# A change to a kernel

A Trainium2 kernel in raw Bass for eight cores. Each change is traced through the code before it is run; then its result is given, and at the end why.

## The inputs

From the reference program:

~~~python
kernel_name = 'mk_perceiver_d1_seqx_r4_063c63'
~~~

The reference program's inputs, by name, type and shape, before any split over the cores:

~~~text
x: float32 [4, 256, 256]
ctx_1024: float32 [4, 4096, 256]
mask_BxS2_bf0: bool [4, 4096]
L0_xattn_Wq: float32 [256, 256]
L0_xattn_bq: float32 [256]
L0_xattn_Wkv: float32 [256, 512]
L0_xattn_bkv: float32 [512]
L0_xattn_Wout: float32 [256, 256]
L0_xattn_bout: float32 [256]
L0_attn_Wq: float32 [256, 256]
L0_attn_Wk: float32 [256, 256]
L0_attn_Wv: float32 [256, 256]
L0_attn_Wo: float32 [256, 256]
L0_attn_W_gamma: float32 [16]
L0_attn_b_gamma: float32 [16]
L0_attn_W_lambda: float32 [16]
L0_attn_b_lambda: float32 [16]
L0_ffn_gate_w: float32 [8, 256]
L0_ffn_wg: float32 [8, 128, 256]
L0_ffn_wu: float32 [8, 128, 256]
L0_ffn_wd: float32 [8, 256, 128]
L0_ffn_sg: float32 [128, 256]
L0_ffn_su: float32 [128, 256]
L0_ffn_sd: float32 [256, 128]
~~~

## The kernel

This version passes the check below. Parts that the changes do not touch are left out, as marked.

~~~python
from contextlib import ExitStack
import numpy as np
import concourse.bass as bass
import concourse.mybir as mybir
F32 = mybir.dt.float32
F32R = mybir.dt.float32r
BF16 = mybir.dt.bfloat16
U8 = mybir.dt.uint8
ALU = mybir.AluOpType
ACT = mybir.ActivationFunctionType
AX = mybir.AxisListType
CORES = 8
P = 128
B, T, D = 4, 256, 256
S = 4096
H, HD = 16, 16
NC = D // P
NQ = T // P
OWN = 1
CH = 512
NCH = S // CH
KT = S // P
HP = P // HD
PAIRS = H // 2
HALF = S // 2
STEPS_PAIR = 16
STEPS = PAIRS * STEPS_PAIR
BLOCKS = 2 * NQ * NCH
ROW = 64
AUX = 3
USED = AUX + 3 * HD
K_PARTS = (0, 0, 1)
Q_PARTS = (0, 1, 0)
SLOTS = 6
PROBS = 4
RAW = 2
PARTS = 4
LAG = 2
LOWS = 4
SCALE = HD ** -0.5
LN_EPS = 1e-5
NORM_EPS2 = 1e-24
E, F = 8, 128
GROUPS = E // 2
HPB = 4
KS = D + H
SPLIT_PASSES = [(w, t, c) for c in range(NC) for w, t in ((0, 0), (0, 1), (1, 0))]
FIRST_PIECES = [(0, 0, 2), (0, 2, 4), (1, 0, 4), (0, 4, 6), (0, 6, 7), (0, 7, 8), (1, 4, 6), (1, 6, 8)]
CB = 2 * NQ
BEHIND_KEYS = {(6, 0): 1, (6, 1): 1}
WOVEN = 2
TRAIL = {(6, 0): 2, (6, 1): 2, (7, 0): 2}
PRE_UNITS = 2 * (NCH - 3) * WOVEN + sum(BEHIND_KEYS.values()) + sum(TRAIL.values())
LOOP = (
    "WsSSWSsPSWSsPPWSSsPPWSsPPWSsPSWSsPPWSSsPWSPsSWSPsX",
    "WPsSSWPPSsWSPPsSWSPPSWsSPPWSSTPWSsPPWSSsPPWSsPSWSPsX",
    "WPsSSWPPsSWPPsSWSPsSWSsPPWSSsPPWSTPSWSsPPWSSsPPWSsSPWX",
    "sPSWSsPPSWSsPPWSPsSWSPPSWsSPPSWSsPPSWSsPPWSSTPWSsPX",
    "WPsSSWPPsSWPPsSWSsPSWSsPPSWSsPPWSSsPPWSTSPWSsPSWSPsX",
    "WPPSSWsPPSWSsPPSWsSPPWSSsPPWSTSPWSsPSWPSsSWPPPWSsSPWX",
    "sPSWSsPPSWSsPPWSSsPWSsPSWSsPPWSsPPSWSsPPWSsSPWSPPSDX",
    "PTSSPPSDSPPSTSDSPPPSSPPSOSPPSSPPSUSSPPPPP",
)
def make_units():
    units, order = [], []
    first = [p * BLOCKS + b for p, c0, c1 in FIRST_PIECES for b in range(CB * c0, CB * c1)]
    for g in first[0:2 * PRE_UNITS:2]:
        units.append((g, 2))
    left = first[2 * PRE_UNITS:] + list(range(2 * BLOCKS, PAIRS * BLOCKS))
    assert left == list(range(left[0], PAIRS * BLOCKS))
    at, count = left[0], {k: 0 for k in "SPTXDOU"}
    for what in "".join(LOOP):
        if what in "Ws":
            n = 2 if what == "W" and at + 1 < PAIRS * BLOCKS else 1
            order.append(("unit", len(units)))
            units.append((at, n))
            at += n
            continue
        if what == "T":
            order.append(("unit", len(units)))
            units.append(("turn", count["T"]))
        else:
            order.append((what, count[what]))
        count[what] += 1
    assert at == PAIRS * BLOCKS and count == {"S": STEPS, "P": STEPS, "T": PAIRS - 1, "X": PAIRS - 1, "D": 3, "O": 1, "U": 1}
    return units, order
UNITS, ORDER = make_units()
LAST_UNIT = {p: max(n for n, u in enumerate(UNITS) if u[0] != "turn" and u[0] // BLOCKS <= p < (u[0] + u[1]) / BLOCKS) for p in range(PAIRS)}
LAST_BLOCKS = LAST_UNIT[PAIRS - 1]
TURN_UNIT = {u[1]: n for n, u in enumerate(UNITS) if u[0] == "turn"}
PIECE_START = {p * BLOCKS + CB * c0: f"piece{p}_{c0}" for p, c0, _ in FIRST_PIECES}
WARM = {"first": 26, "acc": 3, "x1": 2, "x1T": 2, "gates": 9, "scan": 1, "mix": 4, "ln3": 7, "copy": 3}
def build(nc, x, ctxT_in, mask, carry_in, Wq, Wk, Wv, Wout, wlast_in, cols_in, rows_all, AqT, AkT, AvT, AoT, gateT, guT, downT, out):
    with ExitStack() as top:
        sems = {}
        def sem(name):
            if name not in sems:
                sems[name] = top.enter_context(nc.semaphore(name))
            return sems[name]
        def sb(name, shape, dt=F32, scope=top):
            return scope.enter_context(nc.sbuf_tensor(name, shape, dt))
        ps = top.enter_context(nc.psum_tensor("ps", [P, 8, 512], F32))
        q_parts = nc.dram_tensor("q_parts", (2, D, T), F32)
        x_sb = sb("x_sb", [P, NQ, D])
        ident = sb("ident", [P, P])
        identb = sb("identb", [P, P], BF16)
        stats = sb("stats", [P, NQ, 6])
        mv = sb("mv", [P, NQ, 2])
        veps = sb("veps", [P, NQ])
        rstd = sb("rstd", [P, NQ])
        newt = sb("newt", [P, NQ])
        mhalf = sb("mhalf", [P, NQ])
        cols = sb("cols", [P, 2 * NC + 3])
        bk_col, bq_col = cols[:, 0:NC], cols[:, NC:2 * NC]
        half_rows, not_first = cols[:, 2 * NC:2 * NC + 2], cols[:, 2 * NC + 2:2 * NC + 3]
        zerob = sb("zerob", [P, P], BF16)
        scratch = ExitStack()
        q_high = sb("q_high", [P, NC, T], F32R, scope=scratch)
        scratch.close()
        o_un = sb("o_un", [P, 512])[:, 0:(H - 2) * NQ * (HD + 1)].rearrange("p (h q c) -> p h q c", h=H - 2, q=NQ)
        carry = sb("carry", [H, 1])
        bc = sb("bc", [P, 2 * D + 4 * H])
        bv_bc, bout_bc = bc[:, 0:D], bc[:, D:2 * D]
        gl_bc = bc[:, 2 * D:2 * D + 4 * H].rearrange("p (i h) -> p i h", i=4)
        scrap = sb("scrap", [P, 1])
        scratch = ExitStack()
        sxn = sb("sxn", [P, NQ, D], scope=scratch)
        scratch.close()
        wout_sb = sb("wout_sb", [P, NC, D])
        scratch = ExitStack()
        q_low = sb("q_low", [P, NC, T], F32R, scope=scratch)
        scratch.close()
        accS = sb("accS", [P, T])
        mean_of = sb("mean_of", [P, P])
        sb("behind_q_low", [P, P])
        region = ExitStack()
        ctx_high = [sb(f"ctx_high{i}", [P, NC, CH], F32R, scope=region) for i in range(PARTS)]
        ctx_low = [sb(f"ctx_low{i}", [P, NC, CH], F32R, scope=region) for i in range(PARTS)]
        region.close()
        late = ExitStack()
        third = [sb(f"kslot{4 + i}", [P, HALF], F32R, scope=late) for i in range(2)]
        aqT = sb("aqT", [P, NC, D], scope=late)
        akx = sb("akx", [P, NC, KS], scope=late)
        avT = sb("avT", [P, NC, D], scope=late)
        aoT = sb("aoT", [P, NC, D], scope=late)
        starts = sb("starts", [P, HPB, P], scope=late)
        block_mask = sb("block_mask", [P, HP, HD], scope=late)
        spread = sb("spread", [H, H, HD], scope=late)
        wlast = sb("wlast", [P, 2, D + 2], scope=late)
        late.close()
        sb("region", [P, 2 * PARTS * NC * CH])
        keys = ExitStack()
        kp0 = sb("kp0", [P, 2, S], F32R, scope=keys)
        keys.close()
        last = ExitStack()
        gu = sb("gu", [P, NC, GROUPS * 512 + 256], scope=last)
        wd = sb("wd", [P, E + 1, D], scope=last)
        ao_pad = sb("ao_pad", [P, HPB, D], scope=last)
        gT = sb("gT", [P, NC, E], scope=last)
        lower = sb("lower", [P, E, E], scope=last)
        zeros = sb("zeros", [H, P], scope=last)
        last.close()
        sb("keys", [P, 2 * S])
        loop = ExitStack()
        scratch = ExitStack()
        wk = [sb(f"wk_{n}", [P, NC, D], F32R, scope=scratch) for n in ("high", "low")]
        wv = [sb(f"wv_{n}", [P, NC, D], F32R, scope=scratch) for n in ("high", "low")]
        scratch.close()
        late_p = [sb(f"pT{i}", [P, 4, T], scope=loop) for i in range(2, PROBS)]
        mask_u8 = sb("mask_u8", [KT, P], U8, scope=loop)
        mrow = sb("mrow", [KT, P], scope=loop)
        kslot0 = sb("kslot0", [P, HALF], F32R, scope=loop)
        scratch = ExitStack()
        wk_sb = sb("wk_sb", [P, NC, D], scope=scratch)
        wv_sb = sb("wv_sb", [P, NC, D], scope=scratch)
        wq_sb = sb("wq_sb", [P, NC, D], scope=scratch)
        sxnT = sb("sxnT", [P, NC, T], scope=scratch)
        scratch.close()
        kslot1 = sb("kslot1", [P, HALF], F32R, scope=loop)
        kslot2 = sb("kslot2", [P, HALF], F32R, scope=loop)
        kslot3 = sb("kslot3", [P, HALF], F32R, scope=loop)
        kslot = [kslot0, kslot1, kslot2, kslot3, *third]
        qall = sb("qall", [P, PAIRS, T], F32R, scope=loop)
        pm = sb("pm", [P, PAIRS * BLOCKS], scope=loop)
        nm = sb("nm", [P, 2, 2 * NQ], scope=loop)
        mt = sb("mt", [P, 2, NQ, P], scope=loop)
        raw = ExitStack()
        ctx_raw = [sb(f"ctx_raw{i}", [P, NC, CH], scope=raw) for i in range(RAW)]
        raw.close()
        pT = [sb(f"pT{i}", [P, 4, T], scope=loop) for i in range(2)] + late_p
        keys = ExitStack()
        kp1 = sb("kp1", [P, 2, S], F32R, scope=keys)
        keys.close()
        ahead_of = ExitStack()
        on = sb("on", [P, NQ, D], scope=ahead_of)
        onT = sb("onT", [P, NC, T], scope=ahead_of)
        rden = sb("rden", [P, NQ, H - 2], scope=ahead_of)
        ahead_of.close()
        sb("keys1", [P, 2 * S], scope=loop)
        kp = [kp0, kp1]
        vall = sb("vall", [P, H, KT, HD + 1], scope=loop)
        loop.close()
        rec = ExitStack()
        rlast = sb("rlast", [P, NQ, 2], scope=rec)
        x1T = sb("x1T", [P, NC, T], scope=rec)
# ... lines 206 to 239 left out
        out_sb = sb("out_sb", [P, D], scope=rec)
        rec.close()
        block = top.enter_context(nc.Block())
        NCK = 2 * NCH
        FILL = 16 * 2 * len(K_PARTS)
        LATE = (8 + HPB) * 16
        Q_ROWS = 16 * 2 * len(Q_PARTS)
        def key_bank(c):
            return 4 if c == 1 else 2
        def unit_bank(n):
            if n < PRE_UNITS:
                return 6 if n % 2 else 4
            return 6 if UNITS[n][0] == "turn" or UNITS[n][1] == 1 and n != LAST_BLOCKS else 4
        def score_bank(s):
            return 2 - 2 * (s % 2)
        def read_ahead(n):
            return max(m for m in range(n) if unit_bank(m) == unit_bank(n)) + 1
        def half_slot(pair, half):
            return (2 * pair + half) % SLOTS
        def low_done(c):
            return (sem("ctx_low_first"), c + 1) if c < LOWS else (sem("ctx_low_rest"), c - LOWS + 1)
        def query_rows(a, r, part):
            row = ROW * a + AUX + HD * r
            return qall[row:row + HD, 2:PAIRS, :].bitcast(F32), q_parts[part].rearrange("(c a e) t -> a e c t", a=2, e=HD)[a][:, 2:PAIRS, :]
        def own_rows(pair, a, r):
            head, row = HD * (2 * pair + a), ROW * a + AUX + HD * r
            return qall[row:row + HD, pair, :].bitcast(F32), (q_high, q_low)[Q_PARTS[r]][head:head + HD, 0, :].bitcast(F32)
        @block.sync
        def _(sp):
            def second_rows():
                sp.wait_ge(sem("q_high"), 1)
                sp.wait_ge(sem("q_low"), 1)
                for a in range(2):
                    for r in range(len(Q_PARTS)):
                        sp.dma_start(*own_rows(1, a, r)).then_inc(sem("q_rows1"), 16)
            def load_chunk(c):
                if c >= RAW:
                    sp.wait_ge(*low_done(c - RAW))
                sp.dma_start(ctx_raw[c % RAW][:, :, :], ctxT_in[c]).then_inc(sem(f"ctx_loaded{c % RAW}"), 16)
            def key_rows(pair, dst, dst_lo, lo, hi, done):
                g, p0 = divmod(2 * pair, HP)
                for a in range(2):
                    for r, part in enumerate(K_PARTS):
                        row = ROW * a + AUX + HD * r
                        sp.dma_start(dst[row:row + HD, dst_lo:dst_lo + hi - lo].bitcast(F32),
                                     kp[g][p0 + a:P:HP, part, lo:hi].bitcast(F32)).then_inc(done, 16)
            def piece(pair, c0, c1):
                sp.wait_ge(sem("k_low"), NC * c1 - 1)
                key_rows(pair, kslot[half_slot(pair, c0 // 4)], c0 * CH % HALF, c0 * CH, c1 * CH, sem(f"piece{pair}_{c0}"))
            def fill(pair, half):
                i = half_slot(pair, half)
                key_rows(pair, kslot[i], 0, half * HALF, (half + 1) * HALF, sem(f"slot_filled{i}"))
            def mask_rows(half):
                sp.wait_ge(sem("slot_ones"), 2 * half + 2)
                for a in range(2):
                    sp.dma_start(kslot[half][ROW * a:ROW * a + 1, :].bitcast(F32).rearrange("o (c k) -> o c k", k=P),
                                 mrow[half * KT // 2:(half + 1) * KT // 2, :]).then_inc(sem(f"aux_rows{half}"), 16)
            def copy_aux(half, i):
                sp.wait_ge(sem(f"aux_rows{half}"), 32)
                for a in range(2):
                    sp.dma_start(kslot[i][ROW * a:ROW * a + AUX, :].bitcast(F32),
                                 kslot[half][ROW * a:ROW * a + AUX, :].bitcast(F32)).then_inc(sem(f"aux_rows{i}"), 16)
# ... lines 302 to 334 left out
            for half in range(2):
                sp.wait_ge(sem("v_proj"), 2 * (NCH - 2 + 2 * half))
                copy_aux(half, 4 + half)
                fill(2, half)
# ... lines 339 to 347 left out
                    sp.wait_ge(sem("s2_done"), STEPS_PAIR * (pair - 3) + STEPS_PAIR // 2 * (half + 1))
                    fill(pair, half)
                if pair == 4:
                    for i in range(2):
                        sp.wait_ge(sem(f"slot_filled{half_slot(2, i)}"), FILL)
                        sp.wait_ge(sem(f"slot_filled{half_slot(3, i)}"), FILL)
                    for q, c0, _ in FIRST_PIECES:
                        sp.wait_ge(sem(f"piece{q}_{c0}"), FILL)
                    sp.dma_start(gT[:, :, :], gateT.rearrange("(c p) n -> p c n", p=P)).then_inc(sem("late_loaded"), 16)
                    sp.dma_start(gu[:, :, :], guT.rearrange("(c p) n -> p c n", p=P)).then_inc(sem("late_loaded"), 16)
                    sp.dma_start(wd[:, :, :], downT.rearrange("e f d -> f e d")).then_inc(sem("late_loaded"), 16)
                    sp.wait_ge(sem("ao_padded"), 1)
                    for hh in range(HPB):
                        sp.dma_start(ao_pad[32 * hh:32 * hh + HD, :, :],
                                     AoT.rearrange("(b a r e) o -> b r e a o", a=4, r=2, e=HD)[hh // 2, hh % 2]).then_inc(sem("late_loaded"), 16)
            sp.wait_ge(sem("late_loaded"), LATE)
            sp.wait_ge(sem("out_ready"), 1)
            sp.dma_start(out, out_sb[:, :]).then_inc(sem("out_stored"), 16)
            sp.wait_ge(sem("out_stored"), 16)
        @block.gpsimd
        def _(pool):
            pool.memset(identb[:, :], 0.0).then_inc(sem("pool_const"), 1)
            pool.memset(ident[:, :], 0.0).then_inc(sem("pool_const"), 1)
            pool.memset(mhalf[:, :], -0.5).then_inc(sem("pool_const"), 1)
            pool.memset(mt[:, :, :, :], 0.0).then_inc(sem("pool_const"), 1)
            pool.memset(zerob[:, :], 0.0).then_inc(sem("pool_const"), 1)
            pool.wait_ge(sem("pool_const"), 5)
            for m in (identb, ident):
                pool.affine_select(out=m[:, :], in_=m[:, :], compare_op=ALU.not_equal, fill=1.0, base=0, pattern=[[-1, P]],
                                   channel_multiplier=1).then_inc(sem("ident_ready"), 1)
            pool.memset(mt[:, :, :, 0:P:ROW], 1.0).then_inc(sem("mt_ones"), 1)
            def slot_ones(half):
                for a in range(2):
                    pool.memset(kslot[half][ROW * a:ROW * a + AUX, :].bitcast(F32), 1.0).then_inc(sem("slot_ones"), 1)
                    pool.wait_ge(sem("slot_ones"), 2 * half + a + 1)
            pool.wait_ge(sem("mt_ones"), 1)
            slot_ones(0)
            pool.wait_ge(sem("q_zero"), 1)
            for a in range(2):
                pool.memset(qall[ROW * a:ROW * a + 1, :, :].bitcast(F32), 1.0).then_inc(sem("q_ones"), 1)
            pool.wait_ge(sem("q_ones"), 2)
            def inverse_root(name, n):
                pool.wait_ge(sem(name + "_var"), 1)
                pool.tensor_tensor(rstd[:, 0:n], veps[:, 0:n], mhalf[:, 0:n], ALU.pow).then_inc(sem(name + "_root"), 1)
            def split_low(c):
                pool.wait_ge(sem("ctx_highs"), c + 1)
                if c >= PARTS:
                    pool.wait_ge(sem("v_proj"), 2 * (c - PARTS + 1))
                pool.tensor_tensor(ctx_low[c % PARTS][:, :, :], ctx_raw[c % RAW][:, :, :], ctx_high[c % PARTS][:, :, :].bitcast(F32),
                                   ALU.subtract).then_inc(sem("ctx_low_rest"), 1)
            inverse_root("ln1", NQ)
            pool.wait_ge(sem("wv_high"), 1)
            pool.tensor_tensor(wv[1][:, :, :], wv_sb[:, :, :], wv[0][:, :, :].bitcast(F32), ALU.subtract).then_inc(sem("wv_low"), 1)
            pool.memset(vall[:, :, :, HD], 1.0).then_inc(sem("v_ones"), 1)
            split_low(4)
            pool.wait_ge(sem("q_proj"), NC)
            slot_ones(1)
            split_low(5)
            split_low(6)
            split_low(7)
            def split_max(pair):
                par = pair % 2
                part = sem("mt_parts")
                pool.wait_ge(sem("nm_ready"), pair + 1)
                if pair == 0:
                    pool.wait_ge(sem("mt_ones"), 1)
                if pair >= 2:
                    pool.wait_ge(sem("mt_turned"), pair - 1)
                highs, lows = mt[:, par, :, 1:P:ROW], mt[:, par, :, 2:P:ROW]
                own = nm[:, par, :].rearrange("p (q a) -> p q a", q=NQ)
                pool.tensor_copy(highs.bitcast(F32R), own).then_inc(part, 1)
                pool.wait_ge(part, 2 * pair + 1)
                pool.tensor_tensor(lows, own, highs, ALU.subtract).then_inc(part, 1)
            def constants():
                made = sem("made")
                for m, v in ((spread, 0.0), (starts, 0.0), (block_mask, 1.0)):
                    pool.memset(m[:, :, :], v).then_inc(made, 1)
                pool.memset(mean_of[:, :], 1.0 / D).then_inc(made, 1)
                pool.wait_ge(made, 4)
                pool.affine_select(out=spread[:, :, :], in_=spread[:, :, :], compare_op=ALU.not_equal, fill=1.0, base=0,
                                   pattern=[[-1, H], [0, HD]], channel_multiplier=1).then_inc(made, 1)
                pool.affine_select(out=starts[:, :, :], in_=starts[:, :, :], compare_op=ALU.not_equal, fill=1.0, base=0,
                                   pattern=[[0, HPB], [-1, P]], channel_multiplier=1).then_inc(made, 1)
                pool.affine_select(out=block_mask[:, :, :], in_=block_mask[:, :, :], compare_op=ALU.is_ge, fill=0.0, base=0,
                                   pattern=[[-HD, HP], [0, HD]], channel_multiplier=1).then_inc(made, 1)
                pool.wait_ge(made, 7)
                pool.affine_select(out=block_mask[:, :, :], in_=block_mask[:, :, :], compare_op=ALU.is_ge, fill=0.0, base=HD - 1,
                                   pattern=[[HD, HP], [0, HD]], channel_multiplier=-1).then_inc(sem("consts"), 1)
                pool.wait_ge(sem("bc_loaded"), 32)
                pool.wait_ge(sem("ln1_normed"), NQ)
                pool.tensor_tensor(x_sb[:, :, :], x_sb[:, :, :], bout_bc.unsqueeze(1).broadcast_to([P, NQ, D]),
                                   ALU.add).then_inc(sem("xb_ready"), 1)
                for i, by in ((0, -1.0 / HD), (1, -1.0), (2, 1.0 / HD)):
                    pool.tensor_scalar(gl_bc[:, i, :], gl_bc[:, i, :], by, 1.0, ALU.mult, ALU.mult).then_inc(sem("gates_scaled"), 1)
            def last_constants():
                for i in range(2):
                    pool.wait_ge(sem(f"slot_filled{half_slot(2, i)}"), FILL)
                    pool.wait_ge(sem(f"slot_filled{half_slot(3, i)}"), FILL)
                for q, c0, _ in FIRST_PIECES:
                    pool.wait_ge(sem(f"piece{q}_{c0}"), FILL)
                pool.memset(zeros[:, :], 0.0).then_inc(sem("last_made"), 1)
                pool.memset(lower[:, :, :], 1.0).then_inc(sem("last_made"), 1)
                pool.wait_ge(sem("last_made"), 2)
                pool.affine_select(out=lower[:, :, :], in_=lower[:, :, :], compare_op=ALU.is_gt, fill=0.0, base=0,
                                   pattern=[[1, E], [-1, E]], channel_multiplier=0).then_inc(sem("consts"), 1)
                pool.wait_ge(sem("consts"), 2)
                pool.memset(ao_pad[:, :, :], 0.0).then_inc(sem("ao_padded"), 1)
            for pair in range(PAIRS):
                split_max(pair)
                if pair == 1:
                    pool.wait_ge(sem("v_evacuated"), NCK)
                    constants()
                if pair == 3:
                    last_constants()
            inverse_root("ln2", NQ)
            tok_heads = lambda t, q: t[:, q, :].rearrange("p (h e) -> p h e", h=H)
            def scale_keys(q):
                return pool.tensor_tensor(tok_heads(kk, q), tok_heads(k_sb, q),
                                          sm["kscale"][:, q * H:(q + 1) * H].unsqueeze(2).broadcast_to([P, H, HD]), ALU.mult)
            def weight(hg):
                pool.wait_ge(sem("affinity_copied"), hg + 1)
                pool.wait_ge(sem("scan_done"), hg + 1)
                pool.tensor_tensor(dec[hg][:, :, :], dec[hg][:, :, :], aff[hg][:, :, :], ALU.mult).then_inc(sem("weighted_first"), 1)
# ... lines 471 to 480 left out
        def _(pe):
            def transpose(dst, src, idt, **k):
                return pe.matmul(dst, src, idt, start=True, stop=True, is_transpose=True, **k)
            def turn_tiles(name, bank, src):
                for c in range(NC):
                    for t in range(NQ):
                        m = transpose(ps[:, bank, (c * NQ + t) * P:(c * NQ + t + 1) * P], src[:, t, c * P:(c + 1) * P], ident[:, :])
                m.then_inc(sem(name), 1)
            def keep_zero(n, bank):
                for _ in range(n):
                    m = pe.matmul(ps[:, bank, :], zerob[:, :], identb[:, :].unsqueeze(1).broadcast_to([P, 4, P]), start=True, stop=True)
                return m
            def keep_warm(n, bank):
                for _ in range(n):
                    pe.matmul(ps[:, bank, :], identb[:, :], identb[:, :].unsqueeze(1).broadcast_to([P, 4, P]), start=True, stop=True)
            def project_keys(c, g):
                if g == 0:
                    pe.wait_ge(*low_done(c))
                if c >= 2:
                    pe.wait_ge(sem("k_low"), (1 if c == 2 else 2 * c - 1) + g)
                for n, (wi, ti, dc) in enumerate(SPLIT_PASSES):
                    part = (ctx_high, ctx_low)[ti][c % PARTS]
                    m = pe.matmul(ps[:, key_bank(c) + g, :], wk[wi][:, dc, g * P:(g + 1) * P], part[:, dc, :],
                                  start=n == 0, stop=n == len(SPLIT_PASSES) - 1)
                m.then_inc(sem("k_proj"), 1)
            def project_values(c, half):
                if c == 0:
                    pe.wait_ge(sem("wv_low"), 1)
                else:
                    pe.wait_ge(sem("v_evacuated"), 2 * c - 1 + half)
                for j in range(2):
                    t = 2 * half + j
                    for n, (wi, ti, dc) in enumerate(SPLIT_PASSES):
                        part = (ctx_high, ctx_low)[ti][c % PARTS]
                        m = pe.matmul(ps[:, half, j * D:(j + 1) * D], part[:, dc, t * P:(t + 1) * P], wv[wi][:, dc, :],
                                      start=n == 0, stop=n == len(SPLIT_PASSES) - 1)
                m.then_inc(sem("v_proj"), 1)
            def project_queries(g):
                for c in range(NC):
                    m = pe.matmul(ps[:, 6 + g, 0:T], wq_sb[:, c, g * P:(g + 1) * P], sxnT[:, c, :], start=c == 0, stop=c == NC - 1)
                m.then_inc(sem("q_proj"), 1)
            def max_block(g, bank):
                pair, b = divmod(g, BLOCKS)
                kc, qt, a = b // 4, b // 2 % 2, b % 2
                rows = slice(ROW * a, ROW * a + USED)
                return pe.matmul(ps[:, bank, :], qall[rows, pair, qt * P:(qt + 1) * P],
                                 kslot[half_slot(pair, kc // 4)][rows, kc % 4 * CH:(kc % 4 + 1) * CH], start=True, stop=True)
            def unit(n):
                g0, blocks = UNITS[n]
# ... lines 530 to 537 left out
                for g in range(g0, g0 + blocks):
                    pair, b = divmod(g, BLOCKS)
                    if b == 0 and pair < 2:
                        pe.wait_ge(sem(f"q_rows{pair}"), Q_ROWS)
                    if g == 2 * BLOCKS:
                        pe.wait_ge(sem("q_rows_rest"), Q_ROWS)
                    if g in PIECE_START:
                        pe.wait_ge(sem(PIECE_START[g]), FILL)
                        pe.wait_ge(sem(f"aux_rows{half_slot(pair, b // 16)}"), 32)
                    elif pair >= 2 and b % 16 == 0:
                        i = half_slot(pair, b // 16)
                        pe.wait_ge(sem(f"slot_filled{i}"), FILL * ((pair - 2) // 3 + 1))
# ... lines 550 to 552 left out
            def turn_acc(pair, bank):
                pe.wait_ge(sem("acc_copied"), pair + 1)
                for qt in range(NQ):
                    m = transpose(ps[:, bank, qt * P:(qt + 1) * P], accS[:, qt * P:(qt + 1) * P], ident[:, :])
                m.then_inc(sem("unit_filled"), 1)
            def turn_max(pair):
                pe.wait_ge(sem("mt_parts"), 2 * pair + 2)
                if pair:
                    pe.wait_ge(sem("exp_done"), STEPS_PAIR * pair - 1)
                else:
                    pe.wait_ge(sem("k_low"), NCK)
                for qt in range(NQ):
                    m = transpose(ps[:, score_bank(STEPS_PAIR * pair), qt * P:(qt + 1) * P], mt[:, pair % 2, qt, :], ident[:, :])
                m.then_inc(sem("mt_turned"), 1)
            def scores(s):
# ... lines 568 to 574 left out
                for j in range(2):
                    kt = 2 * u + j
                    for a in range(2):
                        rows = slice(ROW * a, ROW * a + USED)
                        m = pe.matmul(ps[:, score_bank(s) + a, j * T:(j + 1) * T],
                                      kslot[half_slot(pair, kt // 16)][rows, kt % 16 * P:(kt % 16 + 1) * P], qall[rows, pair, :],
                                      start=True, stop=True)
                m.then_inc(sem("s2_done"), 1)
            def weigh(s):
                pair, u = divmod(s, STEPS_PAIR)
                pe.wait_ge(sem("exp_done"), s + 1)
                if s == 0:
                    pe.wait_ge(sem("acc_zero"), 1)
                    pe.wait_ge(sem("v_ones"), 1)
                if u == 0 and pair:
                    pe.wait_ge(sem("acc_copied"), pair)
                for i in range(4):
                    m = pe.matmul(ps[32 * i:32 * i + HD + 1, 7, 0:T], vall[:, 2 * pair + i // 2, 2 * u + i % 2, :],
                                  pT[s % PROBS][:, i, :], start=u == 0, stop=u == STEPS_PAIR - 1, tile_position=(0, 32 * i))
                m.then_inc(sem("pv_done"), 1)
            def centre(i):
                pe.wait_ge(sem("late_loaded"), LATE)
                pe.wait_ge(sem("consts"), 1)
                pe.wait_ge(sem("unit_read"), LAST_BLOCKS + 1)
                if i:
                    pe.wait_ge(sem("centred"), i)
                w = (aqT, akx, avT)[i]
                for c in range(NC):
                    m = pe.matmul(ps[:, 4, 0:D], mean_of[:, :], w[:, c, 0:D], start=c == 0, stop=c == NC - 1)
                m.then_inc(sem("drained"), 1)
            def turn_others():
                pe.wait_ge(sem("on_ready"), 1)
                turn_tiles("drained", 4, on)
            def weigh_others():
                pe.wait_ge(sem("onT_ready"), 1)
                pe.wait_ge(sem("wout_loaded"), 16)
                for t in range(NQ):
                    for c in range(NC):
                        m = pe.matmul(ps[:, 4, t * D:(t + 1) * D], onT[:, c, t * P:(t + 1) * P], wout_sb[:, c, :],
                                      start=c == 0, stop=c == NC - 1)
                m.then_inc(sem("drained"), 1)
# ... lines 616 to 632 left out
            n = 0
            for c in range(3, NCH):
                for i in range(2):
                    project_keys(c, i)
# ... lines 637 to 640 left out
                    for _ in range(WOVEN):
                        unit(n)
                        n += 1
            for c in range(NCH - LAG, NCH):
                for i in range(2):
                    project_values(c, i)
# ... lines 647 to 651 left out
            for what, i in ORDER:
                if what == "S":
                    scores(i)
                elif what == "P":
                    weigh(i)
                elif what == "unit":
                    unit(i)
                elif what == "X":
                    turn_max(i + 1)
                elif what == "D":
                    centre(i)
                elif what == "O":
                    turn_others()
                else:
# ... lines 666 to 695 left out
            def head_of(hg, hh):
                return HP * (hh // 2) + 2 * hg + hh % 2
            def decay_rows(hg):
                if hg >= 2:
                    pe.wait_ge(sem("scan_done"), hg - 1)
                for hh in range(HPB):
                    h = head_of(hg, hh)
                    m = transpose(ps[:, 6 + hg % 2, hh * P:(hh + 1) * P], rho_own[:, h:h + 1].broadcast_to([P, P]), ident[:, :])
                m.then_inc(sem("decay_rows"), 1)
# ... lines 705 to 714 left out
            for hh in range(HPB):
                for g in range(4):
                    rows = slice(32 * g, 32 * (g + 1))
                    m = pe.matmul(ps[:, g, hh * P:(hh + 1) * P], vT[rows, hh // 2, :], q_half[hh % 2][rows, hh // 2, :],
                                  start=True, stop=True, tile_position=(32 * g, 0))
# ... lines 720 to 731 left out
            def mix(hg):
                if hg < 3:
                    pe.wait_ge(sem("weighted_first"), hg + 1)
                else:
                    pe.wait_ge(sem("weighted_rest"), 1)
                if hg:
                    pe.wait_ge(sem("yT_ready"), hg)
                for hh in range(HPB):
                    h = head_of(hg, hh)
                    m = pe.matmul(ps[32 * hh:32 * hh + HD, 5, hg * P:(hg + 1) * P], kk[:, OWN, h * HD:(h + 1) * HD], dec[hg][:, hh, :],
                                  start=True, stop=True, tile_position=(0, 32 * hh))
                m.then_inc(sem("mixed"), 1)
            def y_part(hg):
                pe.wait_ge(sem("yT_ready"), hg + 1)
                if hg == 0:
                    pe.wait_ge(sem("scan_done"), 4)
                return pe.matmul(ps[:, 7, 0:D], yT[:, hg, :], ao_pad[:, hg, :], start=hg == 0, stop=hg == 3)
# ... lines 749 to 772 left out
            y_part(3).then_inc(sem("y_proj"), 1)
            keep_warm(WARM["ln3"], 6)
            pe.wait_ge(sem("ln3_centred"), 1)
            for c in range(NC):
                m = transpose(ps[:, 3, c * P:(c + 1) * P], xn3[:, c * P:(c + 1) * P], ident[:, :])
            m.then_inc(sem("x_turned"), 1)
            keep_warm(WARM["copy"], 6)
            pe.wait_ge(sem("xT_ready"), NQ + 1)
            for c in range(NC):
                m = pe.matmul(ps[:, 7, 0:E], xn3T[:, c, :], gT[:, c, :], start=c == 0, stop=c == NC - 1)
            m.then_inc(sem("logits"), 1)
            def gate_up(i):
                width = 256 if i == GROUPS else 512
                for c in range(NC):
                    m = pe.matmul(ps[:, i, 0:width], xn3T[:, c, :], gu[:, c, i * 512:i * 512 + width],
                                  start=c == 0, stop=c == NC - 1)
                m.then_inc(sem("gu_done"), 1)
            def turn_hidden(i):
                bank = (5, 6, 0, 1, 2)[i]
                experts = (E,) if i == GROUPS else (2 * i, 2 * i + 1)
                pe.wait_ge(sem("h_ready"), experts[-1] + 1)
                for n, e in enumerate(experts):
                    m = transpose(ps[:, bank, n * P:(n + 1) * P], h_sb[:, e, :], ident[:, :])
                m.then_inc(sem("h_turned"), 1)
            def down(i):
                pe.wait_ge(sem("hT_ready"), i + 1)
                if i == 0:
                    pe.wait_ge(sem("logits_read"), 1)
                for e in ((E,) if i == GROUPS else (2 * i, 2 * i + 1)):
                    m = pe.matmul(ps[:, 7, 0:D], hT[:, e, :], wd[:, e, :], start=e == 0, stop=e == E)
                return m
            gate_up(0)
            gate_up(1)
            gate_up(2)
            gate_up(3)
            turn_hidden(0)
            gate_up(GROUPS)
            turn_hidden(1)
            down(0)
            turn_hidden(2)
            down(1)
            turn_hidden(3)
            down(2)
            turn_hidden(GROUPS)
            down(3)
            down(GROUPS).then_inc(sem("down_done"), 1)
        @block.scalar
        def _(act):
            def copy(dst, src):
                return act.activation(dst, src, ACT.Copy)
            act.dma_start(cols[:, :], cols_in).then_inc(sem("cols_loaded"), 16)
            act.dma_start(wq_sb[:, :, :], Wq).then_inc(sem("wq_loaded"), 16)
            def split_high(c):
                act.wait_ge(sem(f"ctx_loaded{c % RAW}"), 16 * (c // RAW + 1))
                if c >= PARTS:
                    act.wait_ge(sem("v_proj"), 2 * (c - PARTS + 1))
                copy(ctx_high[c % PARTS][:, :, :], ctx_raw[c % RAW][:, :, :]).then_inc(sem("ctx_highs"), 1)
            def key_high(c, g):
                act.wait_ge(sem("k_proj"), 2 * c + g + 1)
                act.activation(kp[g][:, 0, c * CH:(c + 1) * CH], ps[:, key_bank(c) + g, :], ACT.Identity,
                               bias=bk_col[:, g:g + 1]).then_inc(sem("k_high"), 1)
            def values(c, half):
                act.wait_ge(sem("v_proj"), 2 * c + half + 1)
                kt = 4 * c + 2 * half
                copy(vall[:, :, kt:kt + 2, 0:HD].rearrange("p h k e -> p k h e"),
                     ps[:, half, :].rearrange("p (k h e) -> p k h e", k=2, h=H)).then_inc(sem("v_evacuated"), 1)
            def query_high(g):
                act.wait_ge(sem("q_proj"), g + 1)
                act.activation(q_high[:, g, :], ps[:, 6 + g, 0:T], ACT.Identity, bias=bq_col[:, g:g + 1]).then_inc(sem("q_high"), 1)
            act.wait_ge(sem("wk_loaded"), 16)
            copy(wk[0][:, :, :], wk_sb[:, :, :]).then_inc(sem("wk_high"), 1)
            split_high(0)
            split_high(1)
            act.wait_ge(sem("wv_loaded"), 16)
            copy(wv[0][:, :, :], wv_sb[:, :, :]).then_inc(sem("wv_high"), 1)
            act.wait_ge(sem("cols_loaded"), 16)
            key_high(0, 0)
            key_high(0, 1)
            split_high(2)
            key_high(1, 0)
            key_high(1, 1)
            act.wait_ge(sem("ln1_turned"), 1)
            copy(sxnT[:, :, :], ps[:, 7, :].rearrange("p (c t) -> p c t", c=NC)).then_inc(sem("ln1T_ready"), 1)
            split_high(3)
            values(0, 0)
            for g in range(NC):
                query_high(g)
            def first_rows(part):
                act.wait_ge(sem("q_low" if part else "q_high"), 1)
                for a in range(2):
                    for r in range(len(Q_PARTS)):
                        if Q_PARTS[r] == part:
                            act.dma_start(*own_rows(0, a, r)).then_inc(sem("q_rows0"), 16)
            first_rows(0)
            key_high(2, 0)
            first_rows(1)
            values(0, 1)
            key_high(2, 1)
            for c in range(3, NCH):
                for i in range(2):
                    key_high(c, i)
                    values(c - LAG, i)
                    if (c, i) == (3, 0):
                        split_high(4)
                if c + LAG < NCH:
                    split_high(c + LAG)
            def qrow(pair):
                act.wait_ge(sem("mt_turned"), pair + 1)
                for a in range(2):
                    copy(qall[ROW * a:ROW * a + AUX, pair, :],
                         ps[ROW * a:ROW * a + AUX, score_bank(STEPS_PAIR * pair), 0:T]).then_inc(sem("qrow_ready"), 1)
            for c in range(NCH - LAG, NCH):
                for i in range(2):
                    if (c, i) == (NCH - 1, 1):
                        qrow(0)
                    values(c, i)
            for s in range(STEPS + 2):
                pair, u = divmod(s, STEPS_PAIR)
                if s < STEPS:
# ... lines 892 to 915 left out
            def queries(i):
                act.activation(q_half[i][:, :, :], ps[:, 5, 0:T].rearrange("p (g t) -> p g t", g=NC), ACT.Copy,
                               scale=half_rows[:, i:i + 1]).then_inc(sem("qv_copied"), 1)
# ... lines 919 to 932 left out
            def mixed(hg):
                act.wait_ge(sem("mixed"), hg + 1)
                copy(yT[:, hg, :], ps[:, 5, hg * P:(hg + 1) * P]).then_inc(sem("yT_ready"), 1)
# ... lines 936 to 945 left out
            def gated(i):
                act.wait_ge(sem("gu_done"), i + 1)
                width = 1 if i == GROUPS else 2
                act.activation(silu[:, 2 * i:2 * i + width, :], ps[:, i, 0:width * F].rearrange("p (e f) -> p e f", e=width),
                               ACT.Silu, scale=rstd[:, 0:1]).then_inc(sem("silu_done"), 1)
            def hidden(i):
                act.wait_ge(sem("h_turned"), i + 1)
                n = 1 if i == GROUPS else 2
                copy(hT[:, 2 * i:2 * i + n, :], ps[:, (5, 6, 0, 1, 2)[i], 0:n * P].rearrange("p (e t) -> p e t", e=n)).then_inc(sem("hT_ready"), 1)
# ... lines 955 to 961 left out
        def _(dve):
            def refine(name, y, v, tmp):
                step = sem(name + "_newton")
                dve.wait_ge(sem(name + "_root"), 1)
                dve.scalar_tensor_tensor(out=tmp, in0=y, scalar=-0.5, in1=y, op0=ALU.mult, op1=ALU.mult).then_inc(step, 1)
                dve.wait_ge(step, 1)
                dve.tensor_tensor(tmp, tmp, v, ALU.mult).then_inc(step, 1)
                dve.wait_ge(step, 2)
                dve.scalar_tensor_tensor(out=y, in0=tmp, scalar=1.5, in1=y, op0=ALU.add, op1=ALU.mult).then_inc(step, 1)
                dve.wait_ge(step, 3)
            def moments(had, tiles):
                n = len(tiles)
                for i, src in enumerate(tiles):
                    dve.bn_stats(stats[:, i, :], src).then_inc(sem("ln_stats"), 1)
                dve.wait_ge(sem("ln_stats"), had + n)
                for i in range(n):
                    dve.bn_aggr(mv[:, i, :], stats[:, i, :]).then_inc(sem("ln_aggr"), 1)
                dve.wait_ge(sem("ln_aggr"), had + n)
            def variance(name, n):
                dve.tensor_scalar(veps[:, 0:n], mv[:, 0:n, 1], LN_EPS, None, ALU.add).then_inc(sem(name + "_var"), 1)
            def normalise(name, tiles):
                n = len(tiles)
                refine(name, rstd[:, 0:n], veps[:, 0:n], newt[:, 0:n])
                for i, (src, dst) in enumerate(tiles):
                    dve.tensor_scalar(dst, src, mv[:, i, 0:1], rstd[:, i:i + 1], ALU.subtract, ALU.mult).then_inc(sem(name + "_normed"), 1)
            def split_low(c):
                dve.wait_ge(sem("ctx_highs"), c + 1)
                dve.tensor_tensor(ctx_low[c][:, :, :], ctx_raw[c % RAW][:, :, :], ctx_high[c][:, :, :].bitcast(F32),
                                  ALU.subtract).then_inc(sem("ctx_low_first"), 1)
            def key_low(c, g):
                cols = slice(c * CH, (c + 1) * CH)
                dve.wait_ge(sem("k_high"), 2 * c + g + 1)
                dve.scalar_tensor_tensor(out=kp[g][:, 1, cols], in0=ps[:, key_bank(c) + g, :], scalar=bk_col[:, g:g + 1],
                                         in1=kp[g][:, 0, cols].bitcast(F32), op0=ALU.add, op1=ALU.subtract).then_inc(sem("k_low"), 1)
            def query_low(g):
                dve.wait_ge(sem("q_high"), g + 1)
                dve.scalar_tensor_tensor(out=q_low[:, g, :], in0=ps[:, 6 + g, 0:T], scalar=bq_col[:, g:g + 1],
                                         in1=q_high[:, g, :].bitcast(F32), op0=ALU.add, op1=ALU.subtract).then_inc(sem("q_low"), 1)
            def read_unit(n):
                g0, blocks = UNITS[n]
                bank = unit_bank(n)
                dve.wait_ge(sem("unit_filled"), n + 1)
                if g0 == "turn":
                    for a in range(2):
                        m = dve.tensor_reduce(o_un[:, 2 * blocks + a, :, :],
                                              ps[:, bank, 0:T].rearrange("p (q a j c) -> p a q c j", q=NQ, a=2, j=2)[:, a, :, 0:HD + 1, :],
                                              AX.X, ALU.add)
                    m.then_inc(sem("unit_read"), 1)
                    return
                dve.tensor_reduce(pm[:, g0:g0 + blocks], ps[:, bank:bank + blocks, :], AX.X, ALU.max).then_inc(sem("unit_read"), 1)
                for pair in range(PAIRS):
                    if n == LAST_UNIT[pair]:
                        dve.wait_ge(sem("unit_read"), n + 1)
                        if pair >= 2:
                            dve.wait_ge(sem("mt_parts"), 2 * (pair - 1))
                        dve.tensor_reduce(nm[:, pair % 2, :], pm[:, pair * BLOCKS:(pair + 1) * BLOCKS].rearrange("p (c r) -> p r c", r=2 * NQ),
                                          AX.X, ALU.max, negate=True).then_inc(sem("nm_ready"), 1)
            dve.memset(qall[:, :, :].bitcast(F32), 0.0).then_inc(sem("q_zero"), 1)
            dve.wait_ge(sem("wk_high"), 1)
            dve.tensor_tensor(wk[1][:, :, :], wk_sb[:, :, :], wk[0][:, :, :].bitcast(F32), ALU.subtract).then_inc(sem("wk_low"), 1)
            split_low(0)
            dve.wait_ge(sem("x_loaded"), 16)
            ln1_tiles = [(x_sb[:, t, :], sxn[:, t, :]) for t in range(NQ)]
            moments(0, [src for src, _ in ln1_tiles])
            variance("ln1", NQ)
            split_low(1)
            normalise("ln1", ln1_tiles)
            dve.wait_ge(sem("cols_loaded"), 16)
            key_low(0, 0)
            key_low(0, 1)
            dve.wait_ge(sem("mask_loaded"), 16)
            dve.tensor_scalar(mrow[:, :], mask_u8[:, :], -3e38, None, ALU.mult).then_inc(sem("mask_ready"), 1)
            split_low(2)
            key_low(1, 0)
            key_low(1, 1)
            query_low(0)
            split_low(3)
            query_low(1)
            key_low(2, 0)
            key_low(2, 1)
            n = 0
            for c in range(3, NCH):
                for i in range(2):
                    key_low(c, i)
                    for _ in range(BEHIND_KEYS.get((c, i), 0) + WOVEN):
                        read_unit(n)
                        n += 1
            for n in range(n, PRE_UNITS):
                read_unit(n)
            dve.wait_ge(sem("unit_read"), PRE_UNITS)
            dve.memset(ps[:, 7, :], 0.0).then_inc(sem("acc_zero"), 1)
            for n in range(PRE_UNITS, LAST_BLOCKS + 1):
                read_unit(n)
            def centre(i):
                w = (aqT, akx, avT)[i]
                dve.wait_ge(sem("drained"), i + 1)
                dve.tensor_tensor(w[:, :, 0:D], w[:, :, 0:D], ps[:, 4, 0:D].unsqueeze(1).broadcast_to([P, NC, D]),
                                  ALU.subtract).then_inc(sem("centred"), 1)
            for what, i in ORDER[ORDER.index(("unit", LAST_BLOCKS)) + 1:]:
                if what == "unit":
                    read_unit(i)
                elif what == "D":
                    centre(i)
            dve.wait_ge(sem("centred"), 2)
            dve.tensor_reduce(akx[:, :, D:KS], akx[:, :, 0:D].rearrange("p c (h e) -> p c h e", h=H), AX.X, ALU.add).then_inc(sem("keys_summed"), 1)
            o_q = o_un[:, :, :, :].rearrange("p h q c -> p q h c")
            rest = (H - 2) * HD
            for i in range(SLOTS):
                dve.wait_ge(sem(f"slot_filled{i}"), FILL * 2)
            dve.wait_ge(sem("unit_read"), len(UNITS))
            dve.reciprocal(rden[:, :, :], o_q[:, :, :, HD]).then_inc(sem("on_parts"), 1)
            dve.tensor_copy(on[:, :, rest:D], bv_bc[:, rest:D].unsqueeze(1).broadcast_to([P, NQ, 2 * HD])).then_inc(sem("on_parts"), 1)
            dve.wait_ge(sem("on_parts"), 2)
            dve.tensor_tensor(on[:, :, 0:rest].rearrange("p q (h e) -> p q h e", h=H - 2), o_q[:, :, :, 0:HD],
                              rden[:, :, :].unsqueeze(3).broadcast_to([P, NQ, H - 2, HD]), ALU.mult).then_inc(sem("on_parts"), 1)
            dve.wait_ge(sem("on_parts"), 3)
            dve.tensor_tensor(on[:, :, 0:rest], on[:, :, 0:rest], bv_bc[:, 0:rest].unsqueeze(1).broadcast_to([P, NQ, rest]),
                              ALU.add).then_inc(sem("on_ready"), 1)
            dve.wait_ge(sem("drained"), 4)
            dve.tensor_copy(onT[:, :, :], ps[:, 4, :].rearrange("p (c t) -> p c t", c=NC)).then_inc(sem("onT_ready"), 1)
            dve.wait_ge(sem("drained"), 5)
            dve.wait_ge(sem("xb_ready"), 1)
            dve.tensor_tensor(x_sb[:, :, :], ps[:, 4, :].rearrange("p (q e) -> p q e", q=NQ), x_sb[:, :, :], ALU.add).then_inc(sem("xb_ready"), 1)
            dve.wait_ge(sem("xb_ready"), 2)
            for t in range(NQ):
                dve.wait_ge(sem("last_proj"), 2 * t + 1)
                dve.reciprocal(rlast[:, t, :], ps[:, 2 * t, D:D + 2]).then_inc(sem("x1_part"), 1)
                dve.wait_ge(sem("x1_part"), 2 * t + 1)
                for a in range(2):
                    dve.wait_ge(sem("last_proj"), 2 * t + a + 1)
                    dve.scalar_tensor_tensor(out=x_sb[:, t, :], in0=ps[:, 2 * t + a, 0:D], scalar=rlast[:, t, a:a + 1], in1=x_sb[:, t, :],
                                             op0=ALU.mult, op1=ALU.add).then_inc(sem("x1_ready" if a else "x1_part"), 1)
                    if a == 0:
                        dve.wait_ge(sem("x1_part"), 2 * t + 2)
            dve.wait_ge(sem("x1_ready"), NQ)
            moments(NQ, [x_sb[:, t, :] for t in range(NQ)])
            variance("ln2", NQ)
            dve.wait_ge(sem("ln2_var"), 1)
            dve.tensor_scalar(floor2[:, :], veps[:, :], NORM_EPS2, None, ALU.mult).then_inc(sem("k_sums"), 1)
            step_n = {}
            def chain(name, ins):
                step_n[name] = step_n.get(name, 0) + 1
                ins.then_inc(sem(name), 1)
                dve.wait_ge(sem(name), step_n[name])
# ... lines 1106 to 1137 left out
            def scan(hg):
                dve.wait_ge(sem("decay_rows"), hg + 1)
                dve.tensor_tensor_scan(flat(dec[hg][:, :, :]), ps[:, 6 + hg % 2, :], flat(starts[:, :, :]), 0.0,
                                       ALU.mult, ALU.add).then_inc(sem("scan_done"), 1)
            def weight(hg):
                dve.wait_ge(sem("affinity"), 1)
                dve.wait_ge(sem("scan_done"), hg + 1)
                dve.tensor_tensor(flat(dec[hg][:, :, :]), flat(dec[hg][:, :, :]), ps[:, hg, :], ALU.mult).then_inc(sem("weighted_rest"), 1)
# ... lines 1146 to 1167 left out
            moments(2 * NQ, [x_sb[:, OWN, :]])
            dve.tensor_scalar(xn3[:, :], x_sb[:, OWN, :], mv[:, 0, 0:1], None, ALU.subtract).then_inc(sem("ln3_centred"), 1)
            variance("ln3", 1)
            refine("ln3", rstd[:, 0:1], veps[:, 0:1], newt[:, 0:1])
# ... lines 1172 to 1174 left out
            chain("route", dve.tensor_reduce(mx1[:, :], lg[:, :], AX.X, ALU.max))
            dve.tensor_scalar(lg[:, :], lg[:, :], mx1[:, :], None, ALU.subtract).then_inc(sem("lg_shifted"), 1)
            dve.wait_ge(sem("lg_exp"), 1)
            chain("route", dve.tensor_reduce(sum1[:, :], pr[:, :], AX.X, ALU.add))
# ... lines 1179 to 1199 left out
def kernel(x, ctx_1024, mask_BxS2_bf0, L0_xattn_Wq, L0_xattn_bq, L0_xattn_Wkv, L0_xattn_bkv, L0_xattn_Wout, L0_xattn_bout,
# ... lines 1201 to 1209 left out
    tiles = lambda w: w.reshape(NC, P, -1).transpose(1, 0, 2)
    cols = np.zeros((P, 2 * NC + 3), np.float32)
    cols[np.arange(P) // HD % 2 == 0, 2 * NC] = 1.0
    cols[np.arange(P) // HD % 2 == 1, 2 * NC + 1] = 1.0
    cols[1:, 2 * NC + 2] = 1.0
    cols[:, 0:NC] = bkv[spread_heads].reshape(NC, P).T
    cols[:, NC:2 * NC] = np.asarray(L0_xattn_bq).reshape(NC, P).T
    wlast = np.zeros((P, 2, D + 2), np.float32)
    for i in range(4):
# ... lines 1219 to 1221 left out
    shared = {
        "Wq": a(tiles(np.asarray(L0_xattn_Wq))), "Wk": a(tiles(Wkv[:, spread_heads])), "Wv": a(tiles(Wkv[:, D:])),
        "Wout": a(tiles(np.asarray(L0_xattn_Wout))), "wlast": wlast, "cols": cols,
        "rows": a(np.concatenate([bkv[D:], *(np.asarray(w) for w in (L0_xattn_bout, L0_attn_W_gamma, L0_attn_b_gamma,
                                                                     L0_attn_W_lambda, L0_attn_b_lambda))])),
# ... lines 1227 to 1233 left out
    for core in range(CORES):
        b, half = divmod(core, 2)
        front, own = xs[b, 0:P][::-1], xs[b, half * P:(half + 1) * P]
        maps.append({"x": a(tiles(np.concatenate([front, own]))),
                     "ctxT": a(cs[b].T.reshape(NC, P, NCH, CH).transpose(2, 1, 0, 3)), "mask": a(ms[b]),
                     "carry": np.full((H, 1), half, np.float32), **shared})
    nc = bacc.Bacc("TRN2", target_bir_lowering=False)
    args = [nc.dram_tensor(f"in_{n}", v.shape, mybir.dt.from_np(v.dtype), kind="ExternalInput").ap()
            for n, v in ((n, maps[0][n]) for n in ("x", "ctxT", "mask", "carry", *shared))]
    o = nc.dram_tensor("own_out", (P, D), F32, kind="ExternalOutput").ap()
# ... lines 1244 to 1248 left out
~~~

## The check

Each version is built for the chip and then run in the instruction-level simulator with its race detector on. The run must end, and the outputs must be finite and agree with the reference within bounds. A version can fail by a data race, a semaphore race, a deadlock, NaN or inf, wrong values, a read of memory that it has not written, or a refusal by the build. The simulator fills memory that was never written with NaN and refuses most reads of bytes that still belong to an earlier tile.

## Change 1, to the kernel above

~~~diff
--- before.py
+++ after.py
@@ -36,6 +36,7 @@
 RAW = 2
 PARTS = 4
 LAG = 2
+COPIED = 5
 LOWS = 4
 SCALE = HD ** -0.5
 LN_EPS = 1e-5
@@ -117,6 +118,9 @@
         scratch = ExitStack()
         q_high = sb("q_high", [P, NC, T], F32R, scope=scratch)
         scratch.close()
+        scratch = ExitStack()
+        k_copy = [sb("k_copy0", [P, CH], scope=scratch)]
+        scratch.close()
         o_un = sb("o_un", [P, 512])[:, 0:(H - 2) * NQ * (HD + 1)].rearrange("p (h q c) -> p h q c", h=H - 2, q=NQ)
         carry = sb("carry", [H, 1])
         bc = sb("bc", [P, 2 * D + 4 * H])
@@ -125,6 +129,9 @@
         scrap = sb("scrap", [P, 1])
         scratch = ExitStack()
         sxn = sb("sxn", [P, NQ, D], scope=scratch)
+        scratch.close()
+        scratch = ExitStack()
+        k_copy.append(sb("k_copy1", [P, CH], scope=scratch))
         scratch.close()
         wout_sb = sb("wout_sb", [P, NC, D])
         scratch = ExitStack()
@@ -404,7 +411,17 @@
             slot_ones(1)
             split_low(5)
             split_low(6)
-            split_low(7)
+            def key_low(c, g):
+                cols = slice(c * CH, (c + 1) * CH)
+                pool.wait_ge(sem("k_copied"), 2 * (c - COPIED) + g + 1)
+                pool.wait_ge(sem("k_high"), 2 * c + g + 1)
+                pool.wait_ge(sem("k_low"), 2 * c + g)
+                pool.tensor_tensor(kp[g][:, 1, cols], k_copy[g][:, :], kp[g][:, 0, cols].bitcast(F32), ALU.subtract).then_inc(sem("k_low"), 1)
+            for c in range(COPIED, NCH):
+                for g in range(NC):
+                    key_low(c, g)
+                if c == COPIED:
+                    split_low(7)
             def split_max(pair):
                 par = pair % 2
                 part = sem("mt_parts")
@@ -829,6 +846,14 @@
                 copy(ctx_high[c % PARTS][:, :, :], ctx_raw[c % RAW][:, :, :]).then_inc(sem("ctx_highs"), 1)
             def key_high(c, g):
                 act.wait_ge(sem("k_proj"), 2 * c + g + 1)
+                if c >= COPIED:
+                    if c > COPIED:
+                        act.wait_ge(sem("k_low"), 2 * c + g - 1)
+                    elif g == 0:
+                        act.wait_ge(sem("q_written0"), 16)
+                        for pair in range(2):
+                            act.wait_ge(sem(f"q_rows{pair}"), Q_ROWS)
+                    act.activation(k_copy[g][:, :], ps[:, key_bank(c) + g, :], ACT.Identity, bias=bk_col[:, g:g + 1]).then_inc(sem("k_copied"), 1)
                 act.activation(kp[g][:, 0, c * CH:(c + 1) * CH], ps[:, key_bank(c) + g, :], ACT.Identity,
                                bias=bk_col[:, g:g + 1]).then_inc(sem("k_high"), 1)
             def values(c, half):
@@ -1042,7 +1067,8 @@
             n = 0
             for c in range(3, NCH):
                 for i in range(2):
-                    key_low(c, i)
+                    if c < COPIED:
+                        key_low(c, i)
                     for _ in range(BEHIND_KEYS.get((c, i), 0) + WOVEN):
                         read_unit(n)
                         n += 1
~~~

### Trace

1. Hunks in order.
- `COPIED = 5` is new.
- `k_copy0` [P, 512] F32 is allocated after `q_high` is closed and before `o_un`.
- `k_copy1`, same shape, is allocated after `sxn` is closed and before `wout_sb`.
- Pool: `split_low(7)` moves behind `key_low(5, 0..1)`, and Pool takes over `key_low` for chunks 5, 6 and 7.
- ACT `key_high`: from chunk 5 it waits on `k_low`, or once on `q_written0`, `q_rows0` and `q_rows1`. It then writes `k_copy[g]` from PSUM and increments `k_copied`.
- DVE: `key_low` runs only for c = 3, 4 in the woven loop.

2. Space. `q_high` is 2*256*4 = 2048 bytes per partition, `k_copy0` is 512*4 = 2048, and `o_un` takes 512*4 = 2048. `sxn`, `k_copy1` and `wout_sb` are 2048 each. Each scope closes before the next allocation, so no later address moves. The layout is unchanged.

3. Are the operands legal? `pool.tensor_tensor(kp[g][:, 1, cols], k_copy[g][:, :], kp[g][:, 0, cols].bitcast(F32), ALU.subtract)` touches SBUF only. The PSUM page of the Trainium skill says GpSimd has no PSUM access, and that is why ACT makes the copy. Shapes are [P, 512] three times. The F32R output has the same form as Pool's `split_low`. The ACT copy reads fp32 PSUM with a [P, 1] bias and writes F32, which is allowed.

4. Is the value the same? DVE formed (ps + bias) - high. Now the copy holds ps + bias in fp32, and Pool subtracts the F32R high part. A multiplier of 1 with one added bias gives the same sum, so the low part is still the remainder of the high part.

5. `k_low` now has two incrementers; can they mix? DVE makes counts 1 to 10, with `key_low(4, 1)` the tenth. Pool `key_low(5, 0)` waits `k_low` >= 10 and makes 11. `key_low(5, 1)` waits 11 and makes 12. `key_low(6, 0)` waits 12; `key_low(7, 1)` waits 15 and makes 16. Every count has one possible source, and Pool never increments while a DVE increment is outstanding. The total 16 = NCK still meets `turn_max(0)`.

6. `k_copied` counts: (5,0) waits 1, (5,1) 2, (6,0) 3, (7,1) 2*2+1+1 = 6. ACT makes six increments. The `k_high` waits are 11, 12, 13 up to 16, which match ACT's sequence, so both inputs are complete when Pool reads.

7. Reuse of `k_copy`. ACT `key_high(6, 0)` waits 2*6-1 = 11, the completion of Pool `key_low(5, 0)`. (6,1) waits 12, (7,0) waits 13, (7,1) waits 14. Each is exactly the previous read of that same buffer.

8. PSUM banks 2 and 3. PE `project_keys(6, 0)` waits `k_low` >= 11. That increment follows Pool's wait for `k_high` 11 and `k_copied` 1, so both ACT reads of bank 2 are finished. `project_keys(7, 1)` waits 14, made after the reads of (6,1). Chunk 5 waits 9 and 10, from DVE's own reads of chunk 4. No DVE read of these banks remains for chunks 5 to 7. `turn_max(0)` writes bank 2 after 16. Banks are covered.

9. First write of `k_copy0` over `q_high`. The readers are the `own_rows` DMAs for pairs 0 and 1, the write to `q_parts`, and DVE `query_low(0)` and `query_low(1)`. Q_ROWS = 16*2*3 = 96, and pair 0's rows come to 4 high + 2 low = 6 DMAs, or 96. `second_rows` also makes 6. For DVE, ACT's `k_proj` >= 11 follows PE's wait for `k_low` 9, which DVE makes after `query_low(1)` on a strict FIFO queue. The increment of `q_written0` is in lines left out, as is its exact count; the wait of 16 fits one DMA.

10. First write of `k_copy1` over `sxn`. PE's transposes read `sxn`, and ACT has waited `ln1_turned` before its copy to `sxnT`. No further wait is needed on this side.

11. Later owners. `o_un` is first written by DVE at a turn unit, behind `unit_filled` from PE, and PE's `turn_max(0)` took `k_low` >= 16 earlier. The last read of `k_copy0` is closed by that. `wout_sb` is filled by a DMA in lines left out. If it were issued as soon as `ln1_turned` allowed, it would collide with `k_copy1`. Its consumer is `weigh_others`, in the last row of `LOOP`, so it may well be late. The printed lines do not show its place; this stays open.

12. Does the move of `split_low(7)` close a cycle? Pool needs `k_high` 11 and 12. PE `project_keys(5, *)` needs `ctx_low_rest` 2 from `split_low(5)`, already issued, and `k_low` 9 and 10 from DVE. ACT's `split_high(6)` comes before `key_high(5, 0)`, so `split_low(6)` is served. ACT's `split_high(7)` follows `key_high(5, 1)` and `values(3, 1)`; the `v_proj` wait of 8 comes from `project_values(3, 1)`. PE `project_keys(7, 0)` waits `ctx_low_rest` 4, and nothing that `split_low(7)` needs lies behind that. No cycle.

13. Can ACT's wait for `q_rows1` lock? `second_rows` needs `q_high` 1 and `q_low` 1, both long made. Its place in the SP queue is left out. Only a wait such as `piece(0, 4, 6)` for `k_low` 11 ahead of it would lock. Unit 8 is pair 1's first block (16 blocks of pair 0 precede it), so the rows are needed about then and `piece(1, 0, 4)` needs only 7. An earlier place is natural.

14. Waits that left DVE. The `k_high` waits of chunks 5 to 7 guarded only the removed reads. `read_unit` keeps `unit_filled`; `LAST_UNIT` handling and `acc_zero` depend on `unit_read`. PE's units in the pre phase need DVE reads only, which now come no later.

15. Key-row DMAs. `piece(0, 4, 6)` waits 11 = Pool `key_low(5, 0)`, group 0; `piece(1, 6, 8)` waits 15 = `key_low(7, 0)`. Group 1 is read from pair 4, behind `s2_done`, after PE's wait for 16. `ctx_raw` under `pT0` and `pT1` is freed through `split_low(7)`, then PE's `project_keys(7, 0)`.

16. Weighing. Counts, banks, buffer reuse and values all close. The riskiest new access is ACT's write of `k_copy0` over `q_high`, closed by the waits on `q_written0` and both `q_rows`. What remains is the unseen place of the `wout_sb` load over `k_copy1`, which would be a data race, and the unseen SP order. The forecast is a pass.

Verdict before the run: it passes the check (chance of passing: 77 in 100).

### Result

The version passed the check. It also gave the right result on a Trainium2 chip.

## Why change 1 passed

A near version failed with a data race:

~~~text
RaceCondition: Single-core race (core 0)
WRITE(k_copy0) without proper synchronization with prior op READ(q_high) that updates q_written0 to 16, but this WRITE only waited on q_written0 >= 0. The prior op is SDMA packets on HWDGE queue of SP (qSPDynamicHW) engines 0,1,2,3,4,5,6,7,8,9,10,11,12,13,14,15 (#33 on engine 0).
Prior Instruction I-98 :  SP DMACopy wait:S[q_high]>=2 out=[dt.float32@q_parts_set:[[256, 128], [32768, 2], [1, 256]]] in=[dt.float32@q_high_set:[[512, 128], [256, 2], [1, 256]]] queue=qSPDynamicHW mode=Copy oob_is_err=True cce_op=AluOpType.bypass single_packet=False ant_dge_precooked=True  update:S[q_written0]+=16
[cut]
~~~

From that version to this one:

~~~diff
--- before.py
+++ after.py
@@ -850,4 +850,8 @@
                     if c > COPIED:
                         act.wait_ge(sem("k_low"), 2 * c + g - 1)
+                    elif g == 0:
+                        act.wait_ge(sem("q_written0"), 16)
+                        for pair in range(2):
+                            act.wait_ge(sem(f"q_rows{pair}"), Q_ROWS)
                     act.activation(k_copy[g][:, :], ps[:, key_bank(c) + g, :], ACT.Identity, bias=bk_col[:, g:g + 1]).then_inc(sem("k_copied"), 1)
                 act.activation(kp[g][:, 0, c * CH:(c + 1) * CH], ps[:, key_bank(c) + g, :], ACT.Identity,
~~~

The change could most easily have broken where ACT first writes `k_copy0`. Those bytes held `q_high`, which DMAs still read after ACT has moved on. The rule, from the DMA skill page, is that only the full completion semaphore shows that a DMA is finished. Here that covers its read of the source.

The near version lacked exactly the `elif g == 0:` branch. Its message pairs the WRITE of `k_copy0` with I-98, an SP DMA that reads `q_high` into `q_parts`, updates `q_written0` to 16 and was met by a wait of only >= 0. `act.wait_ge(sem("q_written0"), 16)` closes that pair.

The message does not name the other DMAs. The six behind `q_rows1` include reads of `q_high`. PE first waits on `q_rows1` itself at unit 8, after `project_keys(5, 0)`; the new `q_rows1` wait takes them directly (not run alone). `q_rows0` was already taken by PE at unit 0, so `k_proj` >= 11 carries it.

Afterwards `act.wait_ge(sem("k_low"), 2 * c + g - 1)` gives 11 to 14, the completion of Pool's previous read of the same buffer. Pool's own `k_low` waits of 10 to 15 keep the shared count in order.

The trace in hindsight. The forecast was right. Step 9 decided it: it listed the DMA readers of `q_high` and the waits that cover them, and the near version's message confirms the `q_written0` pair and its count of 16. Recounted: 96 for each `q_rows`, `k_low` 10 to 16, `k_copied` 1 to 6 and PSUM waits 9 to 14 all stand. Step 14 is false where it says that PE's units in the pre phase need DVE reads only: the unit code also waits for `q_rows`, `aux_rows` and the pieces, and the piece of pair 0 from chunk 4 hangs on `k_low` 11, which Pool now makes. The slip changes nothing here, since step 15 traces that count and the run ended.

Step 9 (source of `q_written0`), step 11 (the `wout_sb` load, and the call of `turn_max(0)`) and step 13 (SP's order) rested on left-out lines. The pass settles for the simulator that the `wout_sb` load does not race with `k_copy1` and that the `q_rows1` wait does not lock. The chip run gave the right result.

To carry over. When a new buffer takes the bytes of a closed one and an engine's compute writes it first, list every sync or scalar DMA that reads the old buffer and check that the first writer has waited, directly or through another engine, for each one's full completion count, or for that of a later DMA of the same queue on the same SDMA engines.
